# A change to a kernel

A Trainium2 kernel in raw Bass. Each change is traced through the code before it is run; then its result is given, and at the end why.

## The inputs

From the reference program:

~~~python
kernel_name = 'mk_flamingo_gated_d2_seqx_r4_a9d166'
~~~

The reference program's inputs, by name, type and shape:

~~~text
x: float32 [2, 512, 512]
ctx_2048: float32 [2, 1024, 512]
mask_BxS2_bk0: bool [2, 1024]
mask_1xSxS2_ff0: float32 [1, 512, 1024]
g_xattn: float32 [2]
g_ffn: float32 [2]
L0_ffn_w_gate_up: float32 [2816, 512]
L0_ffn_w_down: float32 [512, 1408]
L1_xattn_Wq: float32 [512, 2048]
L1_xattn_bq: float32 [2048]
L1_xattn_Wk: float32 [512, 512]
L1_xattn_bk: float32 [512]
L1_xattn_Wv: float32 [512, 512]
L1_xattn_bv: float32 [512]
L1_xattn_Wo: float32 [2048, 512]
L1_xattn_qn_w: float32 [128]
L1_xattn_kn_w: float32 [128]
L1_ffn_w_gate_up: float32 [4096, 512]
L1_ffn_w_down: float32 [512, 2048]
~~~

## The kernel

This version passes the check below. Parts that the changes do not touch are left out, as marked.

~~~python
from contextlib import ExitStack
from collections import namedtuple
import concourse.bass as bass
from concourse import mybir
P = 128
B, S, D, M = 2, 512, 512, 1024
KD = D // P
TB = S // P
NT = B * TB
MC = M // P
I0 = 1408
IC0 = I0 // P
NH, NKV, HD = 16, 4, 128
GROUP = NH // NKV
# ... lines 15 to 36 left out
def pools(nc, ctx):
    def sb(name, shape, dt=F32):
        return ctx.enter_context(nc.sbuf_tensor(name, shape, dt))
    def ps(name, shape, dt=F32):
        return ctx.enter_context(nc.psum_tensor(name, shape, dt))
    def sem(name):
        return ctx.enter_context(nc.semaphore(name))
    return sb, ps, sem
def overlay(nc, name, shape, dt, size):
    return nc.alloc_sbuf_tensor_at(name, shape, dt, offset=nc.sbuf_base - size)
def shared(nc, sb, sb_v):
    v = sb_v("v", [P, MC, NKV * HD])
    qT = sb("qT", [P, NH, S])
    early_ctxT = overlay(nc, "ctxT0", [P, 2, KD, M], F32R, 4 * NH * S)
# ... lines 51 to 53 left out
def broadcast_row(ap, lo, n):
    return ap[lo:lo + n].rearrange("(a n) -> a n", a=1).broadcast_to([P, n])
# ... lines 56 to 65 left out
def wait_alone(engine, *waits):
    for sem, v in waits:
        engine.wait_ge(sem, v)
    if not all(isinstance(v, int) for _, v in waits):
        engine.nop(nofuse=True)
# ... lines 71 to 73 left out
def setup(nc, g, k):
    with ExitStack() as ctx:
        sb, ps, sem = pools(nc, ctx)
# ... lines 77 to 80 left out
        with nc.Block() as block:
# ... lines 82 to 86 left out
            def _(pool):
                pool.memset(g.ident[:, :], 0.0).then_inc(made, 1)
                pool.wait_ge(made, 1)
                pool.affine_select(out=g.ident[:, :], in_=g.ident[:, :], compare_op=ALU.not_equal, fill=1.0,
                                   base=0, pattern=[[-1, P]], channel_multiplier=1).then_inc(made, 1)
                pool.wait_ge(made, 2)
                pool.tensor_copy(g.ident16[:, :], g.ident[:, :]).then_inc(made, 1)
# ... lines 94 to 98 left out
def load_weights(sp, k, a, w_lands, scores_done, readout_done, ring_done):
# ... lines 100 to 104 left out
    sp.dma_start(late.gate_up, k.w0_gu[16 * P:2 * I0, :].rearrange("(t p) d -> p t d", p=P)).then_inc(w_lands[4], 16)
    sp.wait_ge(*ring_done)
    for i in range(KD):
        sp.dma_start(late.down[i], k.w0_d[i * P:(i + 1) * P, :]).then_inc(w_lands[5], 16)
def late_weights(a):
    high, low = a.landing[:, 0, :], a.landing[:, 1, :]
    rest = a.v[:, :, :].rearrange("p c d -> p (c d)")
    return record(gate_up=high[:, 0:6 * D].rearrange("p (t d) -> p t d", d=D),
                  down=[low[:, 0:I0], low[:, I0:2 * I0], rest[:, I0:2 * I0], rest[:, 0:I0]])
def first_attention(nc, g, k, a, w_lands):
    scale = float(D) ** -0.5
    NPIECE = 2 * KD
    RING = 4
    with ExitStack() as ctx:
        sb, ps, sem = pools(nc, ctx)
# ... lines 120 to 138 left out
        psS = ps("psS", [P, M])
        psX = ps("psX", [P, KD, P])
        psT = ps("psT", [P, 2, 4 * P])
        psO = ps("psO", [P, D])
# ... lines 143 to 173 left out
        with nc.Block() as block:
            @block.sync
            def _(sp):
# ... lines 177 to 180 left out
                for n in range(2 * NPIECE):
                    if n == KD:
                        for b in range(B):
                            sp.dma_start(mask8[:, b, :], k.mask[b:b + 1, :].broadcast_to([P, M])).then_inc(mask_in, 16)
# ... lines 185 to 189 left out
                    src, dst = piece(n // NPIECE, n % NPIECE)
                    sp.dma_start(ring(n, dst[0]), src).then_inc(raw_in[n % RING], 16)
                load_weights(sp, k, a, w_lands, (scores, TB), (read_out, TB), (pool_done, POOL_LN + 2 * (NPIECE - KD)))
            @block.gpsimd
            def _(pool):
                for b in range(B):
# ... lines 196 to 201 left out
                    pool.tensor_scalar(nrs[:, t], nrs[:, t], -scale, 1.0, ALU.mult, ALU.mult).then_inc(pool_done, 1)
                for i in range(KD, NPIECE):
                    n = NPIECE + i
                    src, dst = piece(1, i)
                    pool.wait_ge(raw_in[n % RING], 16 * (n // RING + 1))
                    pool.tensor_scalar(dst[0], ring(n, dst[0]), 1.0, 1.0, ALU.mult, ALU.mult).then_inc(pool_done, 1)
                    pool.wait_ge(pool_done, POOL_LN + 2 * (i - KD) + 1)
                    pool.tensor_tensor(dst[1], ring(n, dst[1]), dst[0].bitcast(F32), ALU.subtract).then_inc(pool_done, 1)
            @block.scalar
            def _(act):
                def split_context(pieces):
                    for i in pieces:
                        src, dst = piece(i // NPIECE, i % NPIECE)
                        act.wait_ge(raw_in[i % RING], 16 * (i // RING + 1))
                        act.activation(dst[0], ring(i, dst[0]), ACT.Copy).then_inc(split_h, 1)
                split_context(range(KD))
                def copy_mask(t):
                    act.wait_ge(masks, 2 * B + 1)
                    act.activation(mask_add[:, :], mask_bias[:, t // TB, :], ACT.Copy).then_inc(mask_set, 1)
                def split_x(t):
                    act.wait_ge(x_turned, t + 1)
                    act.activation(xnT[0][:, :, :], psX[:, :, :], ACT.Copy).then_inc(xT_h, 1)
                def exp(t):
                    act.wait_ge(maxed, t + 1)
                    act.activation(probs[:, :], scored[:, :], ACT.Exp, bias=small[:, 0:1], scale=-1.0,
                                   accum_out=small[:, 1:2]).then_inc(exped, 1)
                def split_p(t):
                    for j in range(2):
                        act.wait_ge(p_turned, 2 * t + j + 1)
                        act.activation(probsT[0][:, 4 * j:4 * j + 4, :].rearrange("p c q -> p (c q)"), psT[:, j, :],
                                       ACT.Copy).then_inc(pT_h, 1)
# ... lines 233 to 252 left out
                with act.Fori(2, NT - 2) as t:
# ... lines 254 to 257 left out
            def _(dve):
# ... lines 259 to 265 left out
                def split_context(pieces):
                    for i in pieces:
                        src, dst = piece(i // NPIECE, i % NPIECE)
                        dve.wait_ge(split_h, i + 1)
                        dve.tensor_tensor(dst[1], ring(i, dst[1]), dst[0].bitcast(F32), ALU.subtract).then_inc(split_l, 1)
                def norm_x(t):
                    dve.tensor_scalar(xn[:, :], g.x[:, t, :], mv[:, t, 0:1], nrs[:, ds(t, 1)] if not isinstance(t, int) else nrs[:, t:t + 1],
# ... lines 273 to 291 left out
                def norm_p(t):
# ... lines 293 to 295 left out
                    dve.tensor_scalar(probs[:, :], probs[:, :], small[:, 2:3], weight[:, ds(t // TB, 1)] if not isinstance(t, int) else weight[:, t // TB:t // TB + 1], ALU.mult, ALU.mult).then_inc(p_normed, 1)
# ... lines 297 to 313 left out
                def step(t, ahead1, ahead2, ahead3):
                    split_p(t)
                    if ahead1:
                        top(t + 1)
                    if ahead2:
                        split_x(t + 2)
                    if ahead1:
                        norm_p(t + 1)
                    dve.wait_ge(read_out, t + 1)
                    dve.tensor_tensor(g.x[:, t, :], g.x[:, t, :], psO[:, :], ALU.add).then_inc(added, 1)
                    if isinstance(t, int) and t < 2:
                        split_context(range(NPIECE + 2 * t, NPIECE + 2 * t + 2))
                    if ahead3:
                        dve.wait_ge(x_turned, t + 3)
                        if isinstance(t, int) and t == 1:
                            dve.wait_ge(pool_done, POOL_LN)
                        norm_x(t + 3)
                step(0, True, True, True)
                statistics(1)
                step(1, True, True, True)
                with dve.Fori(2, NT - 3) as t:
                    step(t, True, True, True)
                step(NT - 3, True, True, False)
                step(NT - 2, True, False, False)
                step(NT - 1, False, False, False)
            @block.tensor
            def _(pe):
                def turn_x(t):
                    pe.wait_ge(normed, t + 1)
                    for c in range(KD):
                        m = pe.transpose(psX[:, c, :], xn[:, c * P:(c + 1) * P], g.ident[:, :])
                    m.then_inc(x_turned, 1)
                def score(t, b):
                    pe.wait_ge(xT_h, t + 1)
                    pe.wait_ge(xT_l, t + 1)
                    if b == 1:
                        pe.wait_ge(split_l, NPIECE + KD)
                    for half in range(2):
                        for c in range(KD):
                            m = mm3(pe, psS[:, half * 512:(half + 1) * 512], [x[:, c, :] for x in xnT],
                                    [x[:, c, half * 512:(half + 1) * 512] for x in cT[b]], c == 0, c == KD - 1)
                    m.then_inc(scores, 1)
                def turn_p(t):
                    pe.wait_ge(p_normed, t + 1)
                    for j in range(2):
                        for c in range(4):
                            kc = 4 * j + c
                            m = pe.transpose(psT[:, j, c * P:(c + 1) * P], probs[:, kc * P:(kc + 1) * P], g.ident[:, :])
                        m.then_inc(p_turned, 1)
                def read(t, b):
                    if isinstance(t, int) and t == 0:
                        pe.wait_ge(split_l, NPIECE)
                    if b == 1:
                        pe.wait_ge(pool_done, POOL_LN + 2 * (NPIECE - KD))
                    for j in range(2):
                        pe.wait_ge(pT_h, 2 * t + j + 1)
                        pe.wait_ge(pT_l, 2 * t + j + 1)
                        if j == 0 and not (isinstance(t, int) and t == 0):
                            pe.wait_ge(added, t)
                        for c in range(4 * j, 4 * j + 4):
                            m = mm3(pe, psO[:, :], [x[:, c, :] for x in probsT], [x[:, c, :] for x in cN[b]], c == 0, c == MC - 1)
                    m.then_inc(read_out, 1)
                turn_x(0)
                pe.wait_ge(split_l, KD)
                score(0, 0)
                turn_x(1)
                def step(t, b, b1, ahead2):
                    turn_p(t)
                    if b1 is not None:
                        score(t + 1, b1)
                    if ahead2:
                        turn_x(t + 2)
                    read(t, b)
                step(0, 0, 0, True)
                with pe.Fori(1, TB - 1) as t:
                    step(t, 0, 0, True)
                step(TB - 1, 0, 1, True)
                with pe.Fori(TB, NT - 2) as t:
                    step(t, 1, 1, True)
                step(NT - 2, 1, 1, False)
                step(NT - 1, 1, None, False)
# ... lines 395 to 411 stand in the diff
        shift = sem("w_shift")
        rounded = sem("w_rounded")
        turned = sem("w_turned")
        spread = sem("w_spread")
        kept = sem("w_kept")
        spread_kept = sem("w_spread_kept")
        LAST = NW + ND
        with nc.Block() as block:
            def width(i):
                return I0 if isinstance(i, int) and i >= NW else D
            def source(i):
                if not isinstance(i, int) or i < NH:
                    return a.qT[:, i, :]
                return late.down[i - NW] if i >= NW else late.gate_up[:, i - NH, :]
            @block.vector
            def _(dve):
# ... lines 428 to 439 stand in the diff
                    if isinstance(i, int) and i >= NW:
# ... lines 441 to 517 stand in the diff
    with ExitStack() as ctx:
        sb, ps, sem = pools(nc, ctx)
        stats = sb("q_stats", [P, NT, 6])
        mv = sb("q_mv", [P, NT, 2])
        rstd = sb("q_rstd", [P, NT])
        xn = sb("q_xn", [P, D])
        x_shift = sb("q_x_shift", [P, D])
        x16 = sb("q_x16", [P, D], BF16)
        xT = [sb(f"q_xT{i}", [P, KD, P], BF16) for i in range(2)]
        px, sx, rx = (sb(f"q_{n}", [P, NT]) for n in ("px", "sx", "rx"))
        ph, sh, rh, hs, og = (sb(f"q_{n}", [P, NT]) for n in ("ph", "sh", "rh", "hs", "og"))
        gate = [sb(f"q_gate{i}", [P, 512]) for i in range(2)]
        gate_s = [sb(f"q_gate_silu{i}", [P, 512]) for i in range(2)]
        h = [sb(f"q_h{i}", [P, I0]) for i in range(2)]
        h_shift = [sb(f"q_h_shift{i}", [P, I0]) for i in range(2)]
        h16 = [sb(f"q_h16{i}", [P, I0], BF16) for i in range(2)]
        hT = sb("q_hT", [P, IC0, P], BF16)
        res = sb("q_res", [P, D])
        psG = [ps(f"psG{i}", [P, 512]) for i in range(2)]
        psU = [ps(f"psU{i}", [P, 512]) for i in range(2)]
        psX = ps("q_psX", [P, KD * P], BF16)
        psH = [ps(f"psH{i}", [P, 1024], BF16) for i in range(2)]
        psD = ps("psD", [P, D])
        stat, rstds, normed, x_turned = norm_signals(g, 0)
        x_peaked, x_scaled, x_inverted = sem("q_x_peaked"), sem("q_x_scaled"), sem("q_x_inverted")
        x_shifted, x_rounded, x_kept = sem("q_x_shifted"), sem("q_x_rounded"), sem("q_x_kept")
        gates_done, ups_done = sem("q_gates_done"), sem("q_ups_done")
        gate_scaled, silued, weighted, multiplied = sem("q_gate_scaled"), sem("q_silued"), sem("q_weighted"), sem("q_multiplied")
        h_stats, h_ready = sem("q_h_stats"), sem("q_h_ready")
        h_shifted, h_rounded, h_turned, h_kept = sem("q_h_shifted"), sem("q_h_rounded"), sem("q_h_turned"), sem("q_h_kept")
        downed, rescaled, added = sem("q_downed"), sem("q_rescaled"), sem("q_added")
        first = lambda t, n: isinstance(t, int) and t < n
        def tiles(engine, step):
            def peeled(t):
                step(t, t % 2, t >= 2, t >= 1, t + 1 < NT, t + 2 < NT, t + 3 < NT)
            peeled(0)
            peeled(1)
            with engine.Fori(1, NT // 2 - 2) as j:
                step(2 * j, 0, True, True, True, True, True)
                step(2 * j + 1, 1, True, True, True, True, True)
            for t in range(NT - 4, NT):
                peeled(t)
        with nc.Block() as block:
            @block.sync
            def _(sp):
                load_context(sp, g, k, a, 0)
            @block.gpsimd
            def _(pool):
                pool.wait_ge(*stat.at(2 * NT))
                pool.tensor_scalar(rstd[:, :], mv[:, :, 1], LN_EPS, 1.0, ALU.add, ALU.mult).then_inc(rstds.sem, 1)
                pool.wait_ge(*rstds.at(1))
                pool.tensor_tensor(rstd[:, :], rstd[:, :], g.neghalf[:, 0:NT], ALU.pow).then_inc(rstds.sem, 1)
                def round_x(t):
                    wait_alone(pool, (x_shifted, t + 1))
                    if not first(t, 1):
                        wait_alone(pool, x_turned.at(t))
                    pool.tensor_scalar(x16[:, :], x_shift[:, :], -MAGIC, 1.0, ALU.add, ALU.mult).then_inc(x_rounded, 1)
                def weight(t, b, c):
                    s = (3 * b + c) % 2
                    wait_alone(pool, (silued, 3 * t + c + 1))
                    pool.tensor_tensor(gate_s[s][:, 0:W[c]], gate_s[s][:, 0:W[c]], q.wgu_scale[:, I0 + AT[c]:I0 + AT[c] + W[c]],
                                       ALU.mult).then_inc(weighted, 1)
                def round_h(t, b):
                    wait_alone(pool, (h_shifted, t + 1))
                    if not first(t, 2):
                        wait_alone(pool, (h_turned, t - 1))
                    pool.tensor_scalar(h16[b][:, :], h_shift[b][:, :], -MAGIC, 1.0, ALU.add, ALU.mult).then_inc(h_rounded, 1)
                def step(t, b, before2, before, after, after2, after3):
                    weight(t, b, 1)
                    weight(t, b, 2)
                    if after3:
                        round_x(t + 3)
                    if after:
                        weight(t + 1, 1 - b, 0)
                    round_h(t, b)
                for t in range(3):
                    round_x(t)
                weight(0, 0, 0)
                tiles(pool, step)
            @block.vector
# ... lines 598 to 666 left out
            def _(act):
                def shift_x(t):
# ... lines 669 to 671 left out
                    act.activation(x_shift[:, :], xn[:, :], ACT.Copy, bias=MAGIC, scale=col(rx, t)).then_inc(x_shifted, 1)
                def keep_x(t, b):
# ... lines 674 to 676 left out
                    act.activation(xT[b][:, :, :].rearrange("p c q -> p (c q)"), psX[:, :], ACT.Copy).then_inc(x_kept, 1)
# ... lines 678 to 683 left out
                def shift_h(t, b):
# ... lines 685 to 687 left out
                    act.activation(h_shift[b][:, :], h[b][:, :], ACT.Copy, bias=MAGIC, scale=col(hs, t)).then_inc(h_shifted, 1)
                def keep_h(t):
# ... lines 690 to 692 left out
                    act.activation(hT[:, 0:8, :].rearrange("p c q -> p (c q)"), psH[0][:, :], ACT.Copy).then_inc(h_kept, 1)
                    act.activation(hT[:, 8:IC0, :].rearrange("p c q -> p (c q)"), psH[1][:, 0:(IC0 - 8) * P], ACT.Copy).then_inc(h_kept, 1)
# ... lines 695 to 715 left out
            def _(pe):
# ... lines 717 to 723 left out
                def gate_up(t, b, c):
# ... lines 725 to 729 left out
                    for bank, lo, done in ((psG[s], AT[c], gates_done), (psU[s], I0 + AT[c], ups_done)):
# ... lines 731 to 733 left out
                def turn_h(t, b):
# ... lines 735 to 737 left out
                    for c in range(IC0):
                        m = pe.transpose(psH[c // 8][:, (c % 8) * P:(c % 8 + 1) * P], h16[b][:, c * P:(c + 1) * P], g.ident16[:, :])
                    m.then_inc(h_turned, 1)
                def down(t):
# ... lines 742 to 744 left out
                    for c in range(IC0):
                        m = pe.matmul(psD[:, :], hT[:, c, :], q.wdT[:, c, :], start=(c == 0), stop=(c == IC0 - 1))
                    m.then_inc(downed, 1)
                def step(t, b, before2, before, after, after2, after3):
# ... lines 749 to 756 left out
                    if before:
                        down(t - 1)
# ... lines 759 to 763 left out
                down(NT - 1)
# ... lines 765 to 770 left out
def load_gate_up(sp, g, k, a, c, r):
    for i in range(2):
        f = slice(i * I1 + c * P, i * I1 + (c + 1) * P) if isinstance(c, int) else ds(c * P + i * I1, P)
# ... lines 774 to 783 left out
def project(nc, g, k, a, m, b):
# ... lines 785 to 798 left out
    with ExitStack() as ctx:
        sb, ps, sem = pools(nc, ctx)
# ... lines 801 to 816 left out
        psA = [ps(tag + f"psA{i}", [P, D]) for i in range(2)]
        psT = [ps(tag + f"psT{i}", [P, D]) for i in range(2)]
        psX = ps(tag + "psX", [P, D])
        NQ = len(qk)
        S_ = lambda name, per_batch: Signal(g, "c_" + name, per_batch, b)
# ... lines 822 to 831 left out
        meaned, rooted, scaled, turned, kept_h = (S_(n, NQ) for n in ("meaned", "rooted", "scaled", "turned", "kept_h"))
# ... lines 833 to 845 left out
        with nc.Block() as block:
# ... lines 847 to 870 left out
            def _(pool):
# ... lines 872 to 877 left out
                for i, u in enumerate(qk):
# ... lines 879 to 883 left out
                    if i >= 4:
                        wait_alone(pool, scaled.at(i - 3))
# ... lines 886 to 889 left out
            def _(act):
                def split_w(n):
# ... lines 892 to 898 left out
                    act.activation(w_hl[w % 2][0][:, c, :], landed(n), ACT.Copy).then_inc(w_h.sem, 1)
                def split_context(n):
                    act.wait_ge(*lands[n].at(32 if n < KD else 16))
                    act.activation(context(n)[0], a.v[:, n, :], ACT.Copy).then_inc(ctx_h.sem, 1)
# ... lines 903 to 905 left out
                def keep(u):
                    i = nth[u]
                    act.wait_ge(*turned.at(i + 1))
                    out = psT[i % 2][:, :].rearrange("p (h r) -> p h r", h=GROUP)
                    r = slice(row(u) * P, (row(u) + 1) * P)
                    if u == 0:
                        act.wait_ge(*w_l.at(KD))
                    if u < NK:
                        act.wait_ge(*small_in.at(32))
                        act.activation(a.kT[0][:, :, r], out, ACT.Copy, scale=norm_w[:, 0:1]).then_inc(kept_h.sem, 1)
                    else:
                        act.wait_ge(*qw_made.at(1))
                        h0 = (group(u) - 2) * GROUP
                        act.activation(a.qT[:, h0:h0 + GROUP, r], out, ACT.Copy, scale=qw[:, 0:1]).then_inc(kept_h.sem, 1)
                for u in range(UNITS + LAG):
# ... lines 921 to 936 left out
                    if NK <= u < NK + TB:
                        t = u - NK
                        act.wait_ge(*x_turned.at(t + 1))
                        act.activation(xnT[0][:, :, t * P:(t + 1) * P], psX[:, :].rearrange("p (c q) -> p c q", c=KD), ACT.Copy).then_inc(x_h.sem, 1)
                    if u - LAG in nth:
                        keep(u - LAG)
            @block.vector
            def _(dve):
# ... lines 945 to 967 left out
                for u in range(UNITS + LAG):
                    if u < UNITS:
# ... lines 970 to 974 left out
                        else:
                            out = rows[:, u % 4, :]
                            if nth[u] >= 4:
                                dve.wait_ge(*turned.at(nth[u] - 3))
# ... lines 979 to 988 left out
                    if u - (LAG - 1) in nth:
# ... lines 990 to 993 left out
                        dve.tensor_tensor(r4, r4, roots[:, i % 4, :].unsqueeze(2).broadcast_to([P, GROUP, HD]), ALU.mult).then_inc(scaled.sem, 1)
# ... lines 995 to 1008 left out
            def _(pe):
                def turn(u):
                    i = nth[u]
                    pe.wait_ge(*scaled.at(i + 1))
                    if i >= 2:
                        pe.wait_ge(*kept_h.at(i - 1))
                        pe.wait_ge(*kept_l.at(min(i - 1, NK)))
                    for j in range(GROUP):
                        mm = pe.transpose(psT[i % 2][:, j * P:(j + 1) * P], rows[:, u % 4, j * HD:(j + 1) * HD], g.ident[:, :])
                    mm.then_inc(turned.sem, 1)
                for u in range(UNITS + LAG):
# ... lines 1020 to 1034 left out
                    if NK <= u < NK + TB:
# ... lines 1036 to 1039 left out
                        for c in range(KD):
                            mm = pe.transpose(psX[:, c * P:(c + 1) * P], xn[:, c * P:(c + 1) * P], g.ident[:, :])
                        mm.then_inc(x_turned.sem, 1)
                    if u - LAG in nth:
                        turn(u - LAG)
def out_landings(g, b):
    return [Signal(g, f"o_raw_in{i}", 16 * NH // RAW, b) for i in range(RAW)]
def attend(nc, g, k, a, m, b):
# ... lines 1048 to 1050 left out
    with ExitStack() as ctx:
        sb, ps, sem = pools(nc, ctx)
# ... lines 1053 to 1062 left out
        psS = [ps(tag + f"psS{i}", [P, M]) for i in range(2)]
        psT = [ps(tag + f"psT{i}", [P, S]) for i in range(2)]
        psO = [ps(tag + f"psO{i}", [P, S]) for i in range(2)]
        S_ = lambda name, per_batch: Signal(g, "a_" + name, per_batch, b)
        wo_lands = out_landings(g, b)
        q_h, q_l, kept = S_("q_h", NH), S_("q_l", NH), S_("kept", NH)
        v_h, v_l = S_("v_h", 2 * NKV), S_("v_l", 2 * NKV)
        scores, maxed, exped, inverted, p_ready = (S_(n, NH * QT) for n in ("scores", "maxed", "exped", "inverted", "p_ready"))
        p_turned, pT_h, pT_l, chunks = (S_(n, NH * MC) for n in ("p_turned", "pT_h", "pT_l", "chunks"))
        def number(G, hh):
            return GROUP * G + hh
        def is_first(G, hh, n):
            return isinstance(G, int) and number(G, hh) < n
# ... lines 1076 to 1081 left out
        def run(engine, prologue, step):
# ... lines 1083 to 1085 left out
            with engine.Fori(1, NKV - 1) as G:
# ... lines 1087 to 1090 left out
        def has_ahead(G, hh, t, by, last):
            return not last or number(G, hh) * QT + t + by < NH * QT
        with nc.Block() as block:
# ... lines 1094 to 1098 left out
            def _(pool):
                def split_q(G, hh):
                    if not is_first(G, hh, 2):
                        wait_alone(pool, scores.at(QT * (number(G, hh) - 1)))
                    if isinstance(G, int):
# ... lines 1104 to 1106 left out
                def split_v(G, half):
                    c = slice(4 * half, 4 * half + 4)
                    if not (isinstance(G, int) and G == 0):
                        wait_alone(pool, chunks.at(MC * (GROUP * G - 1) + 4 * half + 4))
                    if isinstance(G, int):
# ... lines 1112 to 1141 left out
            def _(act):
                def exp(G, hh, t):
# ... lines 1144 to 1148 left out
                    act.activation(probs[hh % 2][:, t, :], scored[t % 2][:, :], ACT.Exp, bias=least[:, s:s + 1], scale=-1.0,
                                   accum_out=total[:, s:s + 1]).then_inc(exped.sem, 1)
                def split_p(G, hh, c):
# ... lines 1152 to 1155 left out
                    act.activation(pT[c % 2][0][:, :], psT[c % 2][:, :], ACT.Copy).then_inc(pT_h.sem, 1)
# ... lines 1157 to 1160 left out
                def keep(G, hh):
                    act.wait_ge(*chunks.at(MC * (number(G, hh) + 1)))
                    act.activation(head_of(a.qT, G, hh), psO[hh % 2][:, :], ACT.Copy).then_inc(kept.sem, 1)
                def step(G, hh, last):
                    for t in range(QT):
                        split_p(G, hh, 2 * t)
                        split_p(G, hh, 2 * t + 1)
                        if t == 0 and not is_first(G, hh, 1):
                            keep(*((G, hh - 1) if hh else (G - 1, GROUP - 1)))
# ... lines 1170 to 1172 left out
                keep(NKV - 1, GROUP - 1)
            @block.vector
            def _(dve):
# ... lines 1176 to 1178 left out
                def split_v(G, half):
                    c = slice(4 * half, 4 * half + 4)
                    dve.wait_ge(*v_h.at(2 * G + half + 1))
                    hd = slice(G * HD, (G + 1) * HD) if isinstance(G, int) else ds(G * HD, HD)
# ... lines 1183 to 1233 left out
            def _(pe):
# ... lines 1235 to 1245 left out
                def turn(G, hh, c):
                    n = MC * number(G, hh) + c
                    if c == 0:
                        pe.wait_ge(*p_ready.at(QT * (number(G, hh) + 1)))
                    if not (is_first(G, hh, 1) and c < 2):
                        pe.wait_ge(*pT_l.at(n - 1))
                    for t in range(QT):
                        mm = pe.transpose(psT[c % 2][:, t * P:(t + 1) * P], probs[hh % 2][:, t, c * P:(c + 1) * P], g.ident[:, :])
                    mm.then_inc(p_turned.sem, 1)
                def read(G, hh, c):
# ... lines 1256 to 1259 left out
                    if c == 0:
                        if not is_first(G, hh, 2):
                            pe.wait_ge(*kept.at(number(G, hh) - 1))
# ... lines 1263 to 1269 left out
                def step(G, hh, last):
                    for t in range(QT):
                        turn(G, hh, 2 * t)
                        turn(G, hh, 2 * t + 1)
# ... lines 1274 to 1278 left out
def project_out(nc, g, k, a, m, b):
    with ExitStack() as ctx:
        sb, ps, sem = pools(nc, ctx)
# ... lines 1282 to 1285 left out
        psY = [ps(tag + f"psY{t}", [P, D]) for t in range(TB)]
        S_ = lambda name, per_batch: Signal(g, "o_" + name, per_batch, b)
        raw_in = out_landings(g, b)
        w_h, w_l, o_h, o_l, used = (S_(n, NH) for n in ("w_h", "w_l", "o_h", "o_l", "used"))
        added = S_("added", TB)
        with nc.Block() as block:
            @block.sync
            def _(sp):
                for h in range(RAW, NH):
# ... lines 1295 to 1302 left out
            def _(act):
                def split(h, s, r, turn):
                    act.wait_ge(*raw_in[s].at(16 * (turn + 1)))
                    if not (isinstance(h, int) and h < 2):
                        act.wait_ge(*used.at(h - 1))
                    act.activation(w_hl[r][0][:, :], raw[:, s, :], ACT.Copy).then_inc(w_h.sem, 1)
                    act.activation(o_hl[r][0][:, :], a.qT[:, h, :], ACT.Copy).then_inc(o_h.sem, 1)
                for h in range(RAW):
                    split(h, h, h % 2, 0)
                with act.Fori(1, NH // RAW) as j:
# ... lines 1313 to 1315 left out
            def _(dve):
# ... lines 1317 to 1321 left out
                with dve.Fori(0, NH // RAW) as j:
                    for s in range(RAW):
                        split(RAW * j + s, s, s % 2)
                dve.wait_ge(*used.at(NH))
# ... lines 1326 to 1329 left out
            def _(pe):
# ... lines 1331 to 1338 left out
                with pe.Fori(1, NH // 2 - 1) as j:
                    for r in range(2):
                        head(2 * j + r, r, False, False)
                head(NH - 2, 0, False, False)
                head(NH - 1, 1, False, True)
def second_attention(nc, g, k, a, b):
    with ExitStack() as ctx:
        sb, _, _ = pools(nc, ctx)
# ... lines 1347 to 1353 left out
def last_ffn(nc, g, k, a, out):
    with ExitStack() as ctx:
        sb, ps, sem = pools(nc, ctx)
# ... lines 1357 to 1359 left out
        with ExitStack() as ctx1:
# ... lines 1361 to 1377 left out
            with nc.Block() as block:
                @block.sync
                def _(sp):
                    with sp.Fori(1, FC // RAW) as j:
# ... lines 1382 to 1393 left out
                def _(act):
                    def split_w(c, s, turn):
                        r = s % 2
                        act.wait_ge(raw_in[s], 32 * turn + 32)
                        if not (isinstance(c, int) and c < 2):
                            act.wait_ge(upped, 2 * c - 2)
                        act.activation(w_hl[r][0][:, :, :, :].rearrange("p g c f -> p (g c f)"), raw[s][:, :, :, :].rearrange("p g c f -> p (g c f)"),
                                       ACT.Copy).then_inc(w_h, 1)
                    split_w(0, 0, 0)
                    split_w(1, 1, 0)
                    for t in range(NT):
                        act.wait_ge(*x_turned.at(t + 1))
                        act.activation(xnT[0][:, :, t * P:(t + 1) * P], psX[t % 2][:, :].rearrange("p (c q) -> p c q", c=KD), ACT.Copy).then_inc(x_h, 1)
# ... lines 1407 to 1415 left out
                    with act.Fori(0, FC // RAW - 1) as j:
# ... lines 1417 to 1424 left out
                def _(dve):
# ... lines 1426 to 1460 left out
                    with dve.Fori(0, FC // RAW - 1) as j:
# ... lines 1462 to 1469 left out
                def _(pe):
                    for t in range(NT):
# ... lines 1472 to 1474 left out
                        for c in range(KD):
                            m = pe.transpose(psX[t % 2][:, c * P:(c + 1) * P], xn[t % 2][:, c * P:(c + 1) * P], g.ident[:, :])
# ... lines 1477 to 1490 left out
                    with pe.Fori(1, FC // 2) as j:
                        for r in range(2):
                            gate_up(2 * j + r, r, False)
        with ExitStack() as ctx2:
# ... lines 1495 to 1499 left out
            with nc.Block() as block:
# ... lines 1501 to 1510 left out
                def _(act):
                    def split(c, s, turn):
                        r = s % 2
                        act.wait_ge(d_in[s], 16 * turn + 16)
                        if not (isinstance(c, int) and c < 2):
                            act.wait_ge(used, c - 1)
                        act.activation(d_hl[r][0][:, :], d_raw[:, s, :], ACT.Copy).then_inc(d_h, 1)
                        act.activation(h_hl[r][0][:, :], hid[:, c, :], ACT.Copy).then_inc(h_h, 1)
                    for c in range(RAW):
                        split(c, c, 0)
                    with act.Fori(1, FC // RAW) as j:
# ... lines 1522 to 1524 left out
                def _(dve):
# ... lines 1526 to 1531 left out
                    with dve.Fori(0, FC // RAW) as j:
# ... lines 1533 to 1539 left out
                def _(pe):
# ... lines 1541 to 1551 left out
                    with pe.Fori(1, FC // 2 - 1) as j:
# ... lines 1553 to 1556 left out
def flamingo_gated(nc, k, out):
    with ExitStack() as ctx:
        sb, _, sem = pools(nc, ctx)
        g = record(x=sb("x", [P, NT, D]), ident=sb("ident", [P, P]), ident16=sb("ident16", [P, P], BF16),
# ... lines 1561 to 1565 left out
        with ExitStack() as ctx2:
# ... lines 1567 to 1569 left out
            q = record(wguT=sb2("wguT", [P, KD, 2 * I0], BF16), wdT=sb2("wdT", [P, IC0, D], BF16),
                       wgu_scale=sb2("wgu_scale", [P, 2 * I0]), wd_scale=sb2("wd_scale", [P, D]), w_lands=w_lands)
# ... lines 1572 to 1608 left out
~~~

## The check

Each version is built for the chip and then run in the instruction-level simulator with its race detector on. The run must end, and the outputs must be finite and agree with the reference within bounds. A version can fail by a data race, a semaphore race, a deadlock, NaN or inf, wrong values, a read of memory that it has not written, or a refusal by the build. The simulator fills memory that was never written with NaN and refuses most reads of bytes that still belong to an earlier tile. The race detector takes semaphore waits and drains, with what follows from them, as order. Queue order serves between TensorE's matmuls and transposes, except in the row-tile case below; on another engine it does not order a compute instruction's write after an earlier compute instruction's read, whatever the distance. It also counts as data races, when nothing orders them, two engines on one PSUM bank and 32-partition quadrant, reads included; two matmuls from different row tiles of one tiling mode into one bank and quadrant; and two Pool instructions in which different Q7 cores both read or both write the same 16 partitions, the cores being counted from each operand's start partition. A wait on an engine's compute instruction covers its earlier compute instructions. Most reads of SBUF or PSUM bytes last written under another tensor's name are refused, padding included.

## Change 1, to the kernel above

~~~diff
--- before.py
+++ after.py
@@ -395,17 +395,18 @@
 def col(ap, t):
     return ap[:, t:t + 1] if isinstance(t, int) else ap[:, ds(t, 1)]
 def quantised_weights(nc, g, k, a, q):
+    NB = 4
     NW = 2 * I0 // P
     ND = D // P
     with ExitStack() as ctx:
         sb, ps, sem = pools(nc, ctx)
         late = late_weights(a)
-        peak = sb("w_peak", [P, 2])
-        scl = sb("w_scale", [P, 2])
-        inv = sb("w_inv", [P, 2])
-        shifted = [sb(f"w_shifted{i}", [P, I0]) for i in range(2)]
-        whole = [sb(f"w_whole{i}", [P, I0], BF16) for i in range(2)]
-        psW = [ps(f"psW{i}", [P, 1024], BF16) for i in range(2)]
+        peak = sb("w_peak", [P, NB])
+        scl = sb("w_scale", [P, NB])
+        inv = sb("w_inv", [P, NB])
+        shifted = [sb(f"w_shifted{i}", [P, I0]) for i in range(NB)]
+        whole = [sb(f"w_whole{i}", [P, I0], BF16) for i in range(NB)]
+        psW = [ps(f"psW{i}", [P, 1024], BF16) for i in range(NB)]
         psV = [ps(f"psV{i}", [P, 1024], BF16) for i in range(2)]
         psB = [ps(f"psB{i}", [P, P]) for i in range(2)]
         peaked, scaled, inverted = sem("w_peaked"), sem("w_scaled"), sem("w_inverted")
@@ -428,12 +429,12 @@
                 def scale(i, b):
                     dve.tensor_reduce(peak[:, b:b + 1], source(i), AX, ALU.max, apply_absolute_value=True).then_inc(peaked, 1)
                     dve.wait_ge(peaked, i + 1)
-                    if not (isinstance(i, int) and i < 2):
-                        dve.wait_ge(spread, i - 1)
+                    if not (isinstance(i, int) and i < NB):
+                        dve.wait_ge(spread, i - NB + 1)
                     dve.tensor_scalar(scl[:, b:b + 1], peak[:, b:b + 1], 1.0 / QMAX, QEPS, ALU.mult, ALU.max).then_inc(scaled, 1)
                     dve.wait_ge(scaled, i + 1)
-                    if not (isinstance(i, int) and i < 2):
-                        dve.wait_ge(shift, i - 1)
+                    if not (isinstance(i, int) and i < NB):
+                        dve.wait_ge(shift, i - NB + 1)
                     dve.reciprocal(inv[:, b:b + 1], scl[:, b:b + 1]).then_inc(inverted, 1)
                 def keep_scale(i, b):
                     dve.wait_ge(spread, i + 1)
@@ -441,77 +442,87 @@
                         out = q.wd_scale[:, (i - NW) * P:(i - NW + 1) * P]
                     else:
                         out = q.wgu_scale[:, i * P:(i + 1) * P] if isinstance(i, int) else q.wgu_scale[:, ds(i * P, P)]
-                    dve.tensor_copy(out, psB[b][:, :]).then_inc(spread_kept, 1)
+                    dve.tensor_copy(out, psB[b % 2][:, :]).then_inc(spread_kept, 1)
                 for n in range(LAST):
                     if n < NW and n % 4 == 0 and n <= NH:
                         dve.wait_ge(q.w_lands[n // 4], 16)
                     if n == NW:
                         dve.wait_ge(q.w_lands[5], 16 * ND)
-                    scale(n, n % 2)
-                    if n >= 1:
-                        keep_scale(n - 1, (n - 1) % 2)
-                keep_scale(LAST - 1, (LAST - 1) % 2)
+                    scale(n, n % NB)
+                    if n >= 2:
+                        keep_scale(n - 2, (n - 2) % NB)
+                for n in range(LAST - 2, LAST):
+                    keep_scale(n, n % NB)
             @block.scalar
             def _(act):
                 def round_up(i, b):
                     act.wait_ge(inverted, i + 1)
-                    if not (isinstance(i, int) and i < 2):
-                        act.wait_ge(rounded, i - 1)
+                    if not (isinstance(i, int) and i < NB):
+                        act.wait_ge(rounded, i - NB + 1)
                     act.activation(shifted[b][:, 0:width(i)], source(i), ACT.Copy, bias=MAGIC, scale=inv[:, b:b + 1]).then_inc(shift, 1)
                 def keep(i, b):
                     act.wait_ge(turned, i + 1)
                     if isinstance(i, int) and i >= NW:
                         o = slice((i - NW) * P, (i - NW + 1) * P)
                         act.activation(q.wdT[:, 0:8, o], psW[b][:, :].rearrange("p (c o) -> p c o", c=8), ACT.Copy).then_inc(kept, 1)
-                        act.activation(q.wdT[:, 8:IC0, o], psV[b][:, 0:(IC0 - 8) * P].rearrange("p (c o) -> p c o", c=IC0 - 8), ACT.Copy).then_inc(kept, 1)
+                        act.activation(q.wdT[:, 8:IC0, o], psV[b % 2][:, 0:(IC0 - 8) * P].rearrange("p (c o) -> p c o", c=IC0 - 8), ACT.Copy).then_inc(kept, 1)
                     else:
                         o = slice(i * P, (i + 1) * P) if isinstance(i, int) else ds(i * P, P)
                         act.activation(q.wguT[:, :, o], psW[b][:, 0:KD * P].rearrange("p (c o) -> p c o", c=KD), ACT.Copy).then_inc(kept, 1)
-                round_up(0, 0)
-                round_up(1, 1)
-                with act.Fori(0, (NH - 2) // 2) as j:
-                    for b in range(2):
-                        keep(2 * j + b, b)
-                        round_up(2 * j + b + 2, b)
-                for n in range(NH - 2, LAST):
-                    keep(n, n % 2)
-                    if n + 2 < LAST:
-                        round_up(n + 2, n % 2)
+                for n in range(NB - 1):
+                    round_up(n, n)
+                with act.Fori(0, NH // NB - 1) as j:
+                    for b in range(NB):
+                        keep(NB * j + b, b)
+                        round_up(NB * j + b + NB - 1, (b + NB - 1) % NB)
+                for n in range(NH - NB, LAST):
+                    keep(n, n % NB)
+                    if n + NB - 1 < LAST:
+                        round_up(n + NB - 1, (n + NB - 1) % NB)
             @block.gpsimd
             def _(pool):
                 def whole_numbers(i, b):
                     wait_alone(pool, (shift, i + 1))
-                    if not (isinstance(i, int) and i < 2):
-                        wait_alone(pool, (turned, i - 1))
+                    if not (isinstance(i, int) and i < NB):
+                        wait_alone(pool, (turned, i - NB + 1))
                     pool.tensor_scalar(whole[b][:, 0:width(i)], shifted[b][:, 0:width(i)], -MAGIC, 1.0, ALU.add, ALU.mult).then_inc(rounded, 1)
-                whole_numbers(0, 0)
-                whole_numbers(1, 1)
-                with pool.Fori(1, NW // 2) as j:
-                    for b in range(2):
-                        whole_numbers(2 * j + b, b)
-                for n in range(NW, LAST):
-                    whole_numbers(n, n % 2)
+                for n in range(NB):
+                    whole_numbers(n, n)
+                with pool.Fori(1, NW // NB) as j:
+                    for b in range(NB):
+                        whole_numbers(NB * j + b, b)
+                for n in range(NW // NB * NB, LAST):
+                    whole_numbers(n, n % NB)
             @block.tensor
             def _(pe):
+                def spread_scale(i, b):
+                    if not (isinstance(i, int) and i < 2):
+                        pe.wait_ge(spread_kept, i - 1)
+                    pe.wait_ge(scaled, i + 1)
+                    pe.matmul(psB[b % 2][:, :], scl[:, b:b + 1].broadcast_to([P, P]), g.ident[:, :], start=True, stop=True).then_inc(spread, 1)
                 def turn(i, b):
                     down = isinstance(i, int) and i >= NW
-                    if not (isinstance(i, int) and i < 2):
-                        pe.wait_ge(kept, i - 1 + (max(0, i - 2 - NW + 1) if down else 0))
-                        pe.wait_ge(spread_kept, i - 1)
-                    pe.wait_ge(scaled, i + 1)
-                    pe.matmul(psB[b][:, :], scl[:, b:b + 1].broadcast_to([P, P]), g.ident[:, :], start=True, stop=True).then_inc(spread, 1)
+                    if not (isinstance(i, int) and i < NB):
+                        pe.wait_ge(kept, i - NB + 1 + (max(0, i - NB - NW + 1) if down else 0))
+                    if down and i >= NW + 2:
+                        pe.wait_ge(kept, NW + 2 * (i - 1 - NW))
                     pe.wait_ge(rounded, i + 1)
                     for c in range(width(i) // P):
-                        dst = psW[b][:, c * P:(c + 1) * P] if c < 8 else psV[b][:, (c - 8) * P:(c - 7) * P]
+                        dst = psW[b][:, c * P:(c + 1) * P] if c < 8 else psV[b % 2][:, (c - 8) * P:(c - 7) * P]
                         m = pe.transpose(dst, whole[b][:, c * P:(c + 1) * P], g.ident16[:, :])
                     m.then_inc(turned, 1)
-                turn(0, 0)
-                turn(1, 1)
-                with pe.Fori(1, NW // 2) as j:
-                    for b in range(2):
-                        turn(2 * j + b, b)
-                for n in range(NW, LAST):
-                    turn(n, n % 2)
+                for n in range(2 * NB):
+                    spread_scale(n, n % NB)
+                    if n >= 2:
+                        turn(n - 2, (n - 2) % NB)
+                with pe.Fori(2, NW // NB) as j:
+                    for b in range(NB):
+                        spread_scale(NB * j + b, b)
+                        turn(NB * j + b - 2, (b - 2) % NB)
+                for n in range(NW // NB * NB, LAST + 2):
+                    if n < LAST:
+                        spread_scale(n, n % NB)
+                    turn(n - 2, (n - 2) % NB)
 def quantised_ffn(nc, g, k, a, q):
     W = [512, 512, I0 - 1024]
     AT = [0, 512, 1024]
~~~

### Trace

**Step 1. The hunks, with constants.** I0=1408, NW=22, ND=4, LAST=26, NH=16, KD=4, IC0=11.
- Allocation: `NB = 4`. `peak`, `scl` and `inv` get 4 columns; `shifted`, `whole` and `psW` get 4 copies; `psV` and `psB` stay at 2.
- DVE `scale`: waits on `spread` and `shift` move from `i - 1` to `i - NB + 1`. `keep_scale` reads `psB[b % 2]` and now trails by two.
- ACT: `round_up` runs three ahead, and `keep` uses `psV[b % 2]`. The loop is `Fori(0, 3)` over four slots.
- Pool: four peeled, `Fori(1, 5)`, then n from 20.
- PE: the scale matmul becomes `spread_scale`, two ahead of `turn`. `psV` has its own `kept` wait. The loop is `Fori(2, 5)` with eight peeled trips and a tail from 20 to 27.

**Step 2. Does PSUM hold it?** `psW` is 1024 bf16 = 2 KiB, so four banks. `psV` takes two and `psB` two if each is bank-padded, eight in all. The outer kernel function discards its `ps` helper, so no outer PSUM tensor shows. `attend` forms 4+2+2 = 8 banks in the same manner, so eight are available.

Could `psB0` and `psB1` share a bank? The old order let matmul i run on `scaled` while `keep_scale(i-1)` read the other `psB`; one shared bank would have been a conflict in the version that passes. The two are therefore in separate banks.

**Step 3. SBUF growth.** `shifted` is now 4×5632 = 22528 B and `whole` 4×2816 = 11264 B, 33792 B plus a few columns. `quantised_ffn` takes `a` and `q` too. Its `h`, `h_shift`, `h16` (28160 B), gates (8192 B), and x, hT and res buffers come to about 48 KB. The scopes of the two calls are left out, but both use the same outer tensors, so the larger peak already fits.

**Step 4. Index coverage.** ACT `round_up`: 0,1,2 peeled. In `Fori(0,3)`, `4j+b+3` gives 3..14. The tail from n=12 gives 15..25 while `n + 3 < 26`. `keep`: 0..11, then 12..25. Each once. Slot of 3 is (0+3)%4=3; of 4 is (1+3)%4=0. Register indices stop at 14, inside `a.qT`'s 16 heads, which `source` demands.

Pool: 0..3, 4..19, 20..25. Register indices stay under NW, so width 512 is right.

PE spreads: 0..7, 8..19, 20..25. Turns: 0..5, then `4j+b-2` gives 6..17, then 18..25. At j=2, b=0 the turn is 6 with slot (-2)%4=2, and 6%4=2.

DVE: `scale` 0..25, `keep_scale` 0..23 in the loop and 24, 25 after.

**Step 5. DVE small columns.** Is `scl[b]` overwritten too early at i? Its readers at i-4 are the PE matmul and the DVE `reciprocal`. `dve.wait_ge(spread, i - NB + 1)` at i=4 asks 1, which is matmul 0. The reciprocal of i-4 precedes reduction i on DVE, and `wait_ge(peaked, i + 1)` covers it. `inv[b]` is read by activation i-4: `shift >= i-3` covers it. For `peak[b]`, the old reader signalled `scaled`, which DVE waited for in the earlier `scale`. Each read after write has its `peaked`, `scaled` or `inverted` wait.

**Step 6. `shifted` and `whole`.** Activation i overwrites what Pool read at i-4; `rounded >= i-3` covers that. At i=3 in the loop, the wait is for 0 and slot 3 is fresh. Pool i overwrites what PE read at i-4; `wait_alone(pool, (turned, i - NB + 1))`, with i=4 asking 1, the first turn. Reads are ordered by `shift >= i+1` and `rounded >= i+1`. Down items use width 1408 on writer and reader alike, so no unwritten column is read.

**Step 7. `psB` with two slots.** Matmul i reuses the bank read by `keep_scale(i-2)`. `pe.wait_ge(spread_kept, i - 1)` at i=2 asks 1, at i=8 asks 7: exactly that copy. The copy waits for `spread >= i+1`. The four-slot `b` reduced mod 2 keeps parity i%2 on both sides.

**Step 8. `psW` and `psV`.** `kept` rises by 1 for items under 22 and by 2 from 22. Turn i reuses the bank of keep(i-4), asking i-3: turn 22 asks 19 and turn 25 asks 22 + max(0, 25-4-22+1)=22, the completion of keep 21. No reused `psW` slot ever held a down item, so the extra term staying zero is right.

`psV[b % 2]`: 22 uses 0, 23 uses 1, 24 uses 0 and 25 uses 1. Turn 24 asks `NW + 2*(24-1-22)` = 24, both copies of keep 22. Turn 25 asks 26, both copies of keep 23. The second copy of each, which reads `psV`, is covered. ACT reads only after `turned >= i+1`, so no bank has PE and ACT in it together.

**Step 9. Can the queues block?** Start: DVE scale 0 and 1 have no cross waits; n=2 adds keep 0, needing spread 0, which needs scaled 1. PE does spread 0, 1, then spread 2 with spread_kept 1 and scaled 3. Scale 2 comes before keep 0 on DVE and does not need PE. Then turn 0 needs round_up 0 and Pool 0, both free.

Middle, n=10: PE spread 10 needs scale 10 and keep_scale 8. Scale 10 needs spread 7 and shift 7. Turn 8 needs round_up 8, which follows keep 5, which needs turn 5, already earlier on PE. It also needs kept 5, which is keep 4.

Could DVE's scale n block on `shift >= n-3`? That is round_up(n-4), behind keep(n-7) and so turn(n-7). PE performs turn(n-7) after spread n-5, before anything that needs scale n. It resolves.

Tail: turn 24 needs keep 22, which needs turn 22; round_up 24 needs keep 21. Turn 25 needs keep 23, after round_up 25, whose predecessor keep 22 is available. DVE's last copies need spreads 24 and 25, asking spread_kept 23 and 24. No cycle.

**Step 10. Semaphores and operands.** Each changed count has one incrementing engine, and totals are unchanged: 26 each, 30 for `kept`. Increments on one engine's compute instructions arrive in order. Matmul and transpose operands keep their kinds: SBUF in, PSUM out. The landing waits stay before scale 0, 4, 8, 12, 16 and 22, and ACT reads a source only after `inverted`, which follows them. PE overlaps nothing across row tiles.

**Step 11. Weighing.** No fault was found. The riskiest new access is the write to `psV[b % 2]` in turns 24 and 25, since the `psW` wait alone would not cover it; `pe.wait_ge(kept, NW + 2 * (i - 1 - NW))` closes it. Some doubt remains over space in left-out scopes and the run-time wait for value 0. The forecast is a pass.

Verdict before the run: it passes the check (chance of passing: 92 in 100).

### Result

The version passed the check.

## Why change 1 passed

A near version failed with a data race:

~~~text
PsumBankConflict: PSUM bank conflict (core 0): DVE READ(psB0) and the earlier PE WRITE(psB0) both use PSUM bank 6, partitions 0-31, and nothing orders them: the earlier instruction is PE instruction #482 and engine DVE is only synchronized with PE instructions through #481.
Prior Instruction I-1459 :  PE Matmult wait:S[w_scaled]>=2 out=[dt.float32@psB0_set+128:[[256, 128], [1, 128]]] in=[dt.float32@ident_set:[[128, 128], [1, 128]], dt.float32@w_scale_set+1:[[4, 128], [0, 128]]] start_tensor_calc=True stop_tensor_calc=True tile_size=(128, 128) tile_position=(0, 0)  update:S[w_spread]++1
[cut]
~~~

From that version to this one:

~~~diff
--- before.py
+++ after.py
@@ -409,5 +409,5 @@
         psW = [ps(f"psW{i}", [P, 1024], BF16) for i in range(NB)]
         psV = [ps(f"psV{i}", [P, 1024], BF16) for i in range(2)]
-        psB = [ps(f"psB{i}", [P, 2, P]) for i in range(2)]
+        psB = [ps(f"psB{i}", [P, P]) for i in range(2)]
         peaked, scaled, inverted = sem("w_peaked"), sem("w_scaled"), sem("w_inverted")
         shift = sem("w_shift")
@@ -443,5 +443,5 @@
                     else:
                         out = q.wgu_scale[:, i * P:(i + 1) * P] if isinstance(i, int) else q.wgu_scale[:, ds(i * P, P)]
-                    dve.tensor_copy(out, psB[b // 2][:, b % 2, :]).then_inc(spread_kept, 1)
+                    dve.tensor_copy(out, psB[b % 2][:, :]).then_inc(spread_kept, 1)
                 for n in range(LAST):
                     if n < NW and n % 4 == 0 and n <= NH:
@@ -497,8 +497,8 @@
             def _(pe):
                 def spread_scale(i, b):
-                    if not (isinstance(i, int) and i < NB):
-                        pe.wait_ge(spread_kept, i - NB + 1)
+                    if not (isinstance(i, int) and i < 2):
+                        pe.wait_ge(spread_kept, i - 1)
                     pe.wait_ge(scaled, i + 1)
-                    pe.matmul(psB[b // 2][:, b % 2, :], scl[:, b:b + 1].broadcast_to([P, P]), g.ident[:, :], start=True, stop=True).then_inc(spread, 1)
+                    pe.matmul(psB[b % 2][:, :], scl[:, b:b + 1].broadcast_to([P, P]), g.ident[:, :], start=True, stop=True).then_inc(spread, 1)
                 def turn(i, b):
                     down = isinstance(i, int) and i >= NW
@@ -512,9 +512,9 @@
                         m = pe.transpose(dst, whole[b][:, c * P:(c + 1) * P], g.ident16[:, :])
                     m.then_inc(turned, 1)
-                for n in range(NB):
-                    spread_scale(n, n)
+                for n in range(2 * NB):
+                    spread_scale(n, n % NB)
                     if n >= 2:
-                        turn(n - 2, n - 2)
-                with pe.Fori(1, NW // NB) as j:
+                        turn(n - 2, (n - 2) % NB)
+                with pe.Fori(2, NW // NB) as j:
                     for b in range(NB):
                         spread_scale(NB * j + b, b)
~~~

The place most easily broken is `psB`. The scale matmul now runs two items ahead of `turn`, while DVE copies an earlier item out. In this version items i and i+1 use `psB[b % 2]` in different banks. Matmul i returns to a bank only after `pe.wait_ge(spread_kept, i - 1)`, which is the copy of item i-2: item 2 asks 1, item 8 asks 7. The copy itself waits for `spread` at i+1.

The near version put four slots in two banks, `psB[b // 2][:, b % 2, :]`, with `pe.wait_ge(spread_kept, i - NB + 1)`. Items 0 and 1 then share `psB0`. The message shows the matmul with `w_scaled` >= 2, `w_scale_set+1` and `psB0_set+128`, which is item 1 in the second half of `psB0`. The DVE read is likely `keep_scale` of item 0, which waits only for `spread` 1. DVE was synchronized through #481 and the matmul is #482, so disjoint columns still met in bank 6.

The deciding rule is per bank and quadrant, not per address. The PSUM page and the message both state it.

`psV`, also kept at two, is held by `pe.wait_ge(kept, NW + 2 * (i - 1 - NW))`: turn 24 asks 24 and turn 25 asks 26, both copies of items 22 and 23.

On a chip. No chip run of this version is shown, and a pass in the simulator leaves that open.

The trace in hindsight. The forecast was right. Step 7 decided it: the `psB` wait names exactly the copy of item i-2. Step 2 had also asked whether `psB0` and `psB1` share a bank, and found them separate. Step 8 closed `psV`. Step 3 rested on left-out scopes for SBUF space. The result settles that doubt, since the version built, and the doubt over a run-time wait for 0, at least in the simulator. Step 11 ranked `psV` as the riskiest access, while the near version failed on `psB`, which step 7 had already covered.

To carry over. When a PSUM buffer gets more slots, work out the bank of each slot and check that no matmul can write a bank while another engine still reads any part of it. A wait sized to the slot count is enough by itself only if no two slots share a bank and quadrant.
